# A change to a kernel

A Trainium2 kernel in raw Bass. Each change is traced through the code before it is run; then its result is given, and at the end why.

## The inputs

From the reference program:

~~~python
kernel_name = 'mk_vit_tower_cls_d2_tok_img1024_r4_d69e80'
~~~

The reference program's inputs, by name, type and shape:

~~~text
x: float32 [8, 512, 256, 4]
cls_tok: float32 [1, 1, 256]
L0_tok_weight: float32 [256, 4]
L0_tok_weighted_sum: float32 [256, 256]
L0_attn_sf_w: float32 [256, 256]
L0_attn_sf_b: float32 [256]
L0_attn_mask: float32 [256, 256]
L0_attn_wq: float32 [256, 256]
L0_attn_bq: float32 [256]
L0_attn_wk: float32 [256, 256]
L0_attn_bk: float32 [256]
L0_attn_wv: float32 [256, 256]
L0_attn_bv: float32 [256]
L0_attn_wo: float32 [256, 256]
L0_attn_bo: float32 [256]
L0_attn_ff1_w: float32 [1024, 256]
L0_attn_ff1_b: float32 [1024]
L0_attn_ff2_w: float32 [256, 1024]
L0_attn_ff2_b: float32 [256]
L0_attn_g1: float32 [256]
L0_attn_b1: float32 [256]
L0_attn_g2: float32 [256]
L0_attn_b2: float32 [256]
L0_attn_g3: float32 [256]
L0_attn_b3: float32 [256]
L0_ffn_w_gate: float32 [704, 256]
L0_ffn_w_up: float32 [704, 256]
L0_ffn_w_down: float32 [256, 704]
L1_attn_w_in: float32 [1024, 256]
L1_attn_b_in: float32 [1024]
L1_attn_w_conv: float32 [512, 1, 4]
L1_attn_b_conv: float32 [512]
L1_attn_w_xproj: float32 [32, 512]
L1_attn_w_dt: float32 [16, 512]
L1_attn_b_dt: float32 [16]
L1_attn_w_out: float32 [256, 512]
L1_ffn_W_qkv: float32 [256, 768]
L1_ffn_b_qkv: float32 [768]
L1_ffn_W_gate: float32 [256, 8]
L1_ffn_b_gate: float32 [8]
L1_ffn_W_experts: float32 [8, 256, 256]
L1_ffn_b_experts: float32 [8, 256]
~~~

## The kernel

This version passes the check below. Parts that the changes do not touch are left out, as marked.

~~~python
import concourse.bass as bass
from concourse import mybir
from contextlib import ExitStack
import numpy as np
FP32 = mybir.dt.float32
BF16 = mybir.dt.bfloat16
U32 = mybir.dt.uint32
ALU = mybir.AluOpType
ACT = mybir.ActivationFunctionType
AX = mybir.AxisListType.X
P = 128
B, S, D, DP1 = 8, 512, 256, 4
# ... lines 13 to 15 left out
I4 = 704
BLK = 16
DI, DS, DC = 2 * D, 16, 4
E = 8
TB = S // P
NT = 1 + B * TB
# ... lines 22 to 29 left out
def tiles(eng, peeled=3, tail=0):
    for s in range(peeled):
        yield s, s % 2, s // 2
    with eng.Fori(0, (NT - peeled - tail) // 2) as i:
        yield 2 * i + peeled, 1, i + peeled // 2
        yield 2 * i + peeled + 1, 0, i + peeled // 2 + 1
    for s in range(NT - tail, NT):
        yield s, s % 2, s // 2
def known(s):
    return s if isinstance(s, int) else 9
def past(eng, sem, value):
    if not isinstance(value, int) or value > 0:
        eng.wait_ge(sem, value)
class Chain:
    def __init__(self, eng, sem, base=0):
        self.eng, self.sem, self.base, self.n = eng, sem, base, 0
    def did(self, ins):
        ins.then_inc(self.sem, 1)
        self.n += 1
    def wait(self):
        self.eng.wait_ge(self.sem, self.base + self.n)
    def link(self, ins):
        self.did(ins)
        self.wait()
class Area:
    def __init__(self, nc, name):
        self.nc, self.name, self.ctx, self.used = nc, name, ExitStack(), []
        self.ctx.callback(self.clear)
    def sb(self, name, shape, dt=FP32):
        return self.ctx.enter_context(self.nc.sbuf_tensor(f"{self.name}_{name}", shape, dt))
    def sem(self, name):
        self.used.append(self.nc.alloc_semaphore(f"{self.name}_{name}"))
        return self.used[-1]
# ... lines 63 to 70 left out
def col(env, name, k=0):
    a, n = COLS[name]
    return env.cols[:, a + k:a + k + 1]
class Ahead:
    def __init__(self, region, sem):
        self.region, self.sem, self.at, self.loads = region, sem, 0, []
# ... lines 77 to 90 left out
    def row(self, src):
# ... lines 92 to 94 left out
    def rows(self, src):
# ... lines 96 to 99 left out
    def start(self, sp):
        for dst, src in self.loads:
            sp.dma_start(dst, src).then_inc(self.sem, 16)
    def wait(self, eng):
        eng.wait_ge(self.sem, 16 * len(self.loads))
def load_weight(sp, dst, src, sem):
    sp.dma_start(dst, src.rearrange("(k p) o -> p k o", p=P)).then_inc(sem, 16)
def pass_constants(nc, env, io):
    a = Area(nc, "const")
    with a.ctx:
# ... lines 110 to 113 left out
        def _(sp):
# ... lines 115 to 117 left out
            sp.dma_start(env.h[0:B, 0, :], io["cls_tok"][0].to_broadcast([B, D])).then_inc(s_in, 16)
# ... lines 119 to 126 left out
def pass_tokens(nc, env, io):
    a = Area(nc, "tok")
    KT = DP1 * KD
    ps = env.ps
    with a.ctx:
# ... lines 132 to 137 left out
        bias = a.sb("bias", [P, D])
# ... lines 139 to 143 left out
        mv = a.sb("mv", [P, 2, 2])
        rs = a.sb("rs", [P, 2, 2])
        t1 = a.sb("t1", [P, 4])
        s_w, s_fold, s_bias, s_wr, s_bc = (a.sem(n) for n in ("w", "fold", "bias", "wr", "bc"))
        s_xin = a.sems("xin", 4)
        s_tok0 = a.sem("tok0")
        s_tok, s_h, s_stat, s_rs, s_x0, s_x0b, s_z, s_T, s_zT, s_sf, s_x, c_dve, c_pool = (
            a.sem(n) for n in ("tok", "h", "stat", "rs", "x0", "x0b", "z", "T", "zT", "sf", "x", "c_dve", "c_pool"))
        block = a.block()
        @block.sync
        def _(sp):
            load_weight(sp, wsT[:, :, :], io["wsT"], s_w)
            sp.dma_start(wd[:, :, :], io["wdT"].rearrange("d o -> (d o)").rearrange("(a n) -> a n", a=1)
                         .to_broadcast([P, DP1 * D]).rearrange("p (d o) -> p d o", d=DP1)).then_inc(s_w, 16)
# ... lines 158 to 170 left out
        def _(pe):
# ... lines 172 to 176 left out
            def tok(s, u, n, part):
                if known(s) == 0:
                    return
                pe.wait_ge(s_xin[2 * part + u], 16 * n + 16 * u)
# ... lines 181 to 185 left out
                last.then_inc(s_tok if part else s_tok0, 1)
            def transposes(s, u):
                pe.wait_ge(s_z, s + 1)
# ... lines 189 to 193 left out
                last.then_inc(s_T, 1)
# ... lines 195 to 213 left out
        def _(act):
            def take_zT(s, u):
                act.wait_ge(s_T, s + 1)
# ... lines 217 to 220 left out
            nc.scalar.copy(bias[:, :], ps[:, 6, 0:D]).then_inc(s_bc, 1)
# ... lines 222 to 228 left out
        def _(pool):
            pool.wait_ge(s_bc, 1)
            for s, u, n in tiles(pool):
                ch = Chain(pool, c_pool, 5 * s)
                pool.wait_ge(s_stat, s + 1)
                if known(s) >= 2:
                    pool.wait_ge(s_z, s - 1)
# ... lines 236 to 238 left out
                ch.link(nc.gpsimd.tensor_tensor(t1[:, 1:2], rs[:, u, 0:1], rs[:, u, 0:1], ALU.mult))
                ch.link(nc.gpsimd.tensor_tensor(t1[:, 2:3], t1[:, 1:2], var, ALU.mult))
                ch.link(nc.gpsimd.tensor_tensor(t1[:, 3:4], t1[:, 2:3], env.eps[:, :], ALU.add))
                nc.gpsimd.tensor_tensor(rs[:, u, 1:2], t1[:, 3:4], env.mhalf[:, :], ALU.pow).then_inc(s_rs, 1)
                pool.wait_ge(s_x0, s + 1)
                nc.gpsimd.tensor_tensor(env.x[:, s, :], x0[:, u, :], bias[:, :], ALU.add).then_inc(s_x0b, 1)
        @block.vector
        def _(dve):
# ... lines 247 to 251 left out
            for k in range(KD):
                last = nc.vector.tensor_copy(b_rep[:, k, :], col(env, "b1", k).to_broadcast([P, P]))
# ... lines 254 to 261 left out
            for s, u, n in tiles(dve, 5):
                ch = Chain(dve, c_dve, s)
# ... lines 264 to 266 left out
                nc.vector.memset(env.gap[0:1, :], 0.0)
                nc.vector.bn_aggr(mv[:, u, :], st[:, :]).then_inc(s_stat, 1)
                dve.wait_ge(s_rs, s + 1)
                if known(s) >= 2:
                    dve.wait_ge(s_x0b, s - 1)
                    dve.wait_ge(s_T, s - 1)
                nc.vector.tensor_scalar(x0[:, u, :], env.h[:, s, :], mv[:, u, 0:1], rs[:, u, 0:1],
                                        ALU.subtract, ALU.mult).then_inc(s_x0, 1)
                dve.wait_ge(s_x0, s + 1)
                nc.vector.tensor_scalar(z[:, u, :], x0[:, u, :], rs[:, u, 1:2], None, ALU.mult).then_inc(s_z, 1)
# ... lines 277 to 280 left out
class Norm:
    def __init__(self, nc, env, a):
        self.nc, self.env = nc, env
        self.st = a.sb("st", [P, 2, 6])
        self.mv = a.sb("mv", [P, 2, 2])
        self.rs = a.sb("rs", [P, 2])
        self.ve = a.sb("ve", [P, 2])
        self.z = a.sb("z", [P, 2, D])
        self.s_stat, self.s_rs, self.s_z, self.c_dve, self.c_pool = (
            a.sem(n) for n in ("stat", "rs", "z", "c_ln", "c_rs"))
    def on_pool(self, pool, s, u):
        nc, env = self.nc, self.env
        pool.wait_ge(self.s_stat, s + 1)
        if known(s) >= 2:
            pool.wait_ge(self.s_z, s - 1)
        nc.gpsimd.tensor_tensor(self.ve[:, u:u + 1], self.mv[:, u, 1:2], env.eps[:, :], ALU.add).then_inc(self.c_pool, 1)
        pool.wait_ge(self.c_pool, s + 1)
        nc.gpsimd.tensor_tensor(self.rs[:, u:u + 1], self.ve[:, u:u + 1], env.mhalf[:, :], ALU.pow).then_inc(self.s_rs, 1)
    def stats(self, dve, src, s, u):
        nc, env = self.nc, self.env
        nc.vector.bn_stats(self.st[:, u, :], src).then_inc(self.c_dve, 1)
        dve.wait_ge(self.c_dve, s + 1)
        nc.vector.memset(env.gap[0:1, :], 0.0)
        nc.vector.bn_aggr(self.mv[:, u, :], self.st[:, u, :]).then_inc(self.s_stat, 1)
    def apply(self, dve, src, s, u, s_T):
        dve.wait_ge(self.s_rs, s + 1)
        if known(s) >= 2:
            dve.wait_ge(s_T, s - 1)
        self.nc.vector.tensor_scalar(self.z[:, u, :], src, self.mv[:, u, 0:1], self.rs[:, u:u + 1],
                                     ALU.subtract, ALU.mult).then_inc(self.s_z, 1)
QK_W = 4 * P
def pass_qkv(nc, env, io):
    a = Area(nc, "qkv")
    ps = env.ps
    with a.ctx:
# ... lines 316 to 324 left out
        ln = Norm(nc, env, a)
        s_rep, s_pb, s_bias, s_fold, s_kbd = (a.sem(n) for n in ("rep", "pb", "bias", "fold", "kbd"))
        s_T, s_zT, s_qk, s_v, s_qkf, s_p0, s_rest, s_p1, s_p2, s_va, s_c, s_cls = (
# ... lines 328 to 334 left out
        def _(sp):
# ... lines 336 to 339 left out
            for s, u, n in tiles(sp, 5):
# ... lines 341 to 354 left out
        def _(pe):
            pe.wait_ge(s_rep, 1)
            pre.wait(pe)
# ... lines 358 to 365 left out
            def transposes(s, u):
                pe.wait_ge(ln.s_z, s + 1)
                if known(s) >= 2:
                    pe.wait_ge(s_zT, s - 1)
                for k in range(KD):
                    last = nc.tensor.transpose(ps[:, u, k * P:(k + 1) * P], ln.z[:, u, k * P:(k + 1) * P],
                                               env.ident[:, :])
                last.then_inc(s_T, 1)
# ... lines 374 to 398 left out
            for s, u, n in tiles(pe, 5):
# ... lines 400 to 408 left out
        def _(act):
# ... lines 410 to 413 left out
            def take_zT(s, u):
                act.wait_ge(s_T, s + 1)
# ... lines 416 to 418 left out
            def take_qk(s, u, n):
# ... lines 420 to 426 left out
                for m in range(4):
                    last = nc.scalar.activation(qkf[:, u, m * P:(m + 1) * P], ps[:, 2 + u, m * P:(m + 1) * P],
                                                ACT.Identity, bias=bias_qk[:, m:m + 1])
# ... lines 430 to 435 left out
            def take_class(s, u, n):
# ... lines 437 to 439 left out
                nc.scalar.activation(cls_s[:, u, :], ps[0:NH, 6 + u, 0:P], ACT.Relu).then_inc(s_cls, 1)
            for s, u, n in tiles(act, 5):
# ... lines 442 to 450 left out
        def _(pool):
            def third(s, u):
                pool.wait_ge(s_p1, s + 1)
                nc.gpsimd.tensor_tensor(parts[:, u, 2, :], rest[:, u, :], parts[:, u, 1, :], ALU.subtract)\
                    .then_inc(s_p2, 1)
            for s, u, n in tiles(pool, 5):
                ln.on_pool(pool, s, u)
# ... lines 458 to 462 left out
        def _(dve):
            for k in range(KD):
                last = nc.vector.tensor_copy(b_rep[:, k, :], col(env, "b2", k).to_broadcast([P, P]))
# ... lines 466 to 479 left out
            def split(s, u):
                dve.wait_ge(s_p0, s + 1)
                past(dve, s_p2, s - 1)
                nc.vector.tensor_tensor(rest[:, u, :], qkf[:, u, :], parts[:, u, 0, :], ALU.subtract).then_inc(s_rest, 1)
                dve.wait_ge(s_rest, s + 1)
                nc.vector.tensor_copy(parts[:, u, 1, :], rest[:, u, :]).then_inc(s_p1, 1)
            def value(s, u, n):
# ... lines 487 to 497 left out
            ln.stats(dve, env.x[:, 0, :], 0, 0)
            for s, u, n in tiles(dve, 5, 2):
                ln.apply(dve, env.x[:, s, :], s, u, s_T)
                if known(s) < NT - 1:
                    ln.stats(dve, env.x[:, s + 1, :], s + 1, 1 - u)
                if known(s) >= 2:
# ... lines 504 to 506 left out
                    value(s - 2, u, n - 1)
            for s in (NT - 2, NT - 1):
                split(s, s % 2)
                value(s, s % 2, s // 2)
HG = 4
NG = NH // HG
HALF = NH // 2
PQ = (0, 0, 0, 1, 1, 2)
PK = (0, 1, 2, 0, 1, 0)
def load_half(sp, io, b, half, qs, ks, v, cls_w, sem):
    heads = slice(half * HALF, (half + 1) * HALF)
    for c in range(len(PQ)):
        for m, dst, part in ((half, qs, PQ[c]), (2 + half, ks, PK[c])):
            src = io["qk_parts"][part, m, :, bass.ds(1 + TB * b, TB), :].rearrange("(h d) n t -> d h (n t)", d=HD)
            sp.dma_start(dst[HD * c:HD * (c + 1), :, :], src).then_inc(sem, 16)
# ... lines 522 to 525 left out
def pass_causal(nc, env, io):
    a = Area(nc, "causal")
    ps = env.ps
    R = HD * len(PQ)
    with a.ctx:
        qs = a.sb("qs", [R, 2, HALF, S], BF16)
# ... lines 532 to 546 left out
        s_sc, s_relu, s_p = (a.sems(n, HG) for n in ("sc", "relu", "p"))
# ... lines 548 to 551 left out
        def _(sp):
# ... lines 553 to 556 left out
            for half in range(2):
                load_half(sp, io, 0, half, qs[:, half], ks[:, half], v[:, half], cls_w[:, half, :], s_load[half])
            env.ahead["mlp"].start(sp)
            with sp.Fori(1, B) as b:
                for half in range(2):
                    sp.wait_ge(s_pv, STEPS * (b - 1) + STEPS // 2 * (half + 1))
                    load_half(sp, io, b, half, qs[:, half], ks[:, half], v[:, half], cls_w[:, half, :], s_load[half])
        @block.tensor
        def _(pe):
# ... lines 566 to 573 left out
            def scores(b, g, kt):
                q = STEPS * b + TB * g + kt
                half, hh = g // 2, HG * (g % 2)
                if kt == 0 and g % 2 == 0:
                    pe.wait_ge(s_load[half], 16 * LOADS * (b + 1))
                for j in range(HG):
                    past(pe, s_p[j] if j % 2 else s_relu[j], q)
                    nc.tensor.matmul(ps[:, j, kt * P:S], ks[:, half, hh + j, kt * P:(kt + 1) * P],
                                     qs[:, half, hh + j, kt * P:S], start=True, stop=True).then_inc(s_sc[j], 1)
# ... lines 583 to 586 left out
            def values(b, g, kt):
                q = STEPS * b + TB * g + kt
                half, hh = g // 2, HG * (g % 2)
                bank = 4 + g % 2
                for j in range(HG):
                    pe.wait_ge(s_p[j], q + 1)
                    last = nc.tensor.matmul(ps[2 * HD * j:2 * HD * j + HD + 1, bank, kt * P:S],
                                            v[:, half, kt, (hh + j) * (HD + 1):(hh + j + 1) * (HD + 1)],
# ... lines 595 to 626 left out
        def _(act):
            def weigh(b, g, kt):
                q = STEPS * b + TB * g + kt
                for j in (0, 2):
                    act.wait_ge(s_sc[j], q + 1)
                    past(act, s_pv, q - 1)
                    nc.scalar.activation(w[:, j, kt % 2, 0:S - kt * P], ps[:, j, kt * P:S], ACT.Relu).then_inc(s_relu[j], 1)
# ... lines 634 to 661 left out
        def _(dve):
            ch = Chain(dve, c_dve)
# ... lines 664 to 670 left out
            ch.link(nc.vector.reciprocal(c8[:, 2, :], c8[:, 1, :]))
            ch.link(nc.vector.tensor_tensor(c8[:, 3, :], c8[:, 0, :], c8[:, 2, :], ALU.mult))
            dve.wait_ge(s_w, 64)
            nc.vector.tensor_tensor(env.o[0:B, 0, :].rearrange("p (h d) -> p h d", d=HD),
                                    v0[0:B, :].rearrange("p (h d) -> p h d", d=HD + 1)[:, :, 0:HD],
                                    c8[:, 3, :].rearrange("p (h a) -> p h a", a=1).to_broadcast([B, NH, HD]), ALU.mult)
# ... lines 677 to 687 left out
            def divide(b, g):
# ... lines 689 to 691 left out
                ch = Chain(dve, c_dve, 5 + 2 * n)
                ch.link(nc.vector.tensor_scalar(den[:, 0, :, :], sums[:, :, :, HD:HD + 1].rearrange("p t j d -> p t (j d)"),
                                                1e-9, None, ALU.add))
                ch.link(nc.vector.reciprocal(den[:, 1, :, :], den[:, 0, :, :]))
                for t in range(TB):
                    o = env.o[:, 1 + TB * b + t, HG * HD * g:HG * HD * (g + 1)].rearrange("p (j d) -> p j d", d=HD)
                    last = nc.vector.tensor_tensor(o, sums[:, t, :, 0:HD],
                                                   den[:, 1, t, :].rearrange("p (j a) -> p j a", a=1)
                                                   .to_broadcast([P, HG, HD]), ALU.mult)
# ... lines 701 to 714 left out
MAGIC = 1.5 * 2.0 ** 22
KI = 6
IP = KI * P
class Quantizer:
    def __init__(self, ch, x, val, spacing, small):
        def blocks(v):
            return v.rearrange("p (n k) -> p n k", k=BLK)
        nb = val.shape[-1] // BLK
        self.ch, self.val, self.spacing = ch, val, spacing
        self.x_blocks, self.val_blocks = blocks(x), blocks(val)
        self.top, self.sc, self.ri, self.r1 = (small[:, i, 0:nb] for i in range(4))
        self.each = [v.rearrange("p (n a) -> p n a", a=1).to_broadcast([P, nb, BLK]) for v in (self.ri, self.sc)]
def round_blocks(nc, rows, done):
    for q in rows:
        q.ch.did(nc.vector.tensor_reduce(q.top, q.x_blocks, AX, ALU.max, apply_absolute_value=True))
    for q in rows:
        q.ch.wait()
        q.ch.did(nc.vector.tensor_scalar(q.sc, q.top, 1.0 / 6.0, 1e-12, ALU.mult, ALU.max))
    for q in rows:
        q.ch.wait()
        q.ch.did(nc.vector.reciprocal(q.r1, q.sc))
    for q in rows:
        q.ch.wait()
        q.ch.did(nc.vector.tensor_scalar(q.ri, q.r1, 1.0 - 2.0 ** -23, None, ALU.mult))
    for q in rows:
        q.ch.wait()
        q.ch.did(nc.vector.tensor_tensor(q.val_blocks, q.x_blocks, q.each[0], ALU.mult))
    for q in rows:
        q.ch.wait()
        q.ch.did(nc.vector.tensor_scalar(q.spacing.bitcast(U32), q.val.bitcast(U32), 0x7F800000, None, ALU.bitwise_and))
    for q in rows:
        q.ch.wait()
        q.ch.did(nc.vector.tensor_scalar(q.spacing, q.spacing, 1.0, MAGIC, ALU.max, ALU.mult))
    for q in rows:
        q.ch.wait()
        q.ch.did(nc.vector.tensor_tensor(q.val, q.val, q.spacing, ALU.add))
    for q, sem in zip(rows, done):
# ... lines 752 to 757 stand in the diff
    KF = FF // P
    T_O, T_Z, X2, FA, FB, F2 = range(6)
    with a.ctx:
        pre = env.ahead["mlp"]
        wo, f1, f2, bo, b2 = pre.wo, pre.f1, pre.f2, pre.bo, pre.b2
        b1 = a.sb("b1", [P, KF])
        oT = a.sb("oT", [P, D])
        zT = a.sb("zT", [P, D])
        f = a.sb("f", [P, KF, P])
        os = a.sb("os", [P, 2, D])
        fp4 = env.ahead["fp4"]
        PIECE = 3 * KI * D // (NT - 1)
        wv, wsp = a.sb("wv", [P, PIECE]), a.sb("wsp", [P, PIECE])
        w_small = a.sb("w_small", [P, 4, PIECE // BLK])
        c_w, s_wr = a.sem("c_w"), a.sem("wr")
        ln = Norm(nc, env, a)
        s_b1, s_b1c, s_g, s_os = (a.sem(n) for n in ("b1s", "b1c", "g", "os"))
        s_A, s_oT, s_xb, s_B, s_x2, s_C, s_zT, s_fa, s_fb, s_ra, s_rb, s_F2, s_hx, s_h, c_pool = (
# ... lines 776 to 781 left out
        def _(pe):
            pre.wait(pe)
# ... lines 784 to 802 left out
            def turn_z(s, u):
                pe.wait_ge(ln.s_z, s + 1)
                past(pe, s_zT, s)
                for k in range(KD):
                    last = nc.tensor.transpose(ps[:, T_Z, k * P:(k + 1) * P], ln.z[:, u, k * P:(k + 1) * P],
                                               env.ident[:, :])
                last.then_inc(s_C, 1)
            def up(s):
                pe.wait_ge(s_zT, s + 1)
                for half, bank, free, done in ((0, FA, s_ra, s_fa), (1, FB, s_rb, s_fb)):
                    past(pe, free, s)
                    for m in range(4):
                        for k in range(KD):
                            f0 = (4 * half + m) * P
                            last = nc.tensor.matmul(ps[:, bank, m * P:(m + 1) * P], f1[:, k, f0:f0 + P],
                                                    zT[:, k * P:(k + 1) * P], start=(k == 0), stop=(k == KD - 1))
                    last.then_inc(done, 1)
# ... lines 820 to 827 left out
            for s, u, n in tiles(pe):
# ... lines 829 to 838 left out
        def _(act):
            def relu_a(s):
                act.wait_ge(s_fa, s + 1)
                past(act, s_F2, s)
                for m in range(4):
                    last = nc.scalar.activation(f[:, m, :], ps[:, FA, m * P:(m + 1) * P], ACT.Relu, bias=b1[:, m:m + 1])
                last.then_inc(s_ra, 1)
            act.wait_ge(s_b1c, 1)
            for s, u, n in tiles(act):
# ... lines 848 to 857 left out
        def _(pool):
            pre.wait(pool)
# ... lines 860 to 864 left out
            for s, u, n in tiles(pool, 3, 2):
# ... lines 866 to 868 left out
                ln.on_pool(pool, s, u)
# ... lines 870 to 874 left out
        def _(dve):
# ... lines 876 to 893 left out
            def round_weights(n):
                if isinstance(n, int) and n == 0:
                    fp4.wait(dve)
                piece = fp4.region[:, bass.ds(PIECE * n, PIECE)]
                q = Quantizer(Chain(dve, c_w, RLINKS * n), piece, wv[:, :], wsp[:, :], w_small)
                env.take_wait_dve()
                round_blocks(nc, (q,), (s_wr,))
                dve.wait_ge(s_wr, n + 1)
                nc.vector.tensor_tensor(piece.rearrange("p (n k) -> p n k", k=BLK), q.val_blocks, q.each[1], ALU.mult)
            for s, u, n in tiles(dve):
# ... lines 904 to 908 left out
                dve.wait_ge(s_x2, s + 1)
                env.take_wait_dve()
                ln.stats(dve, env.x[:, s, :], s, u)
                ln.apply(dve, env.x[:, s, :], s, u, s_C)
                if known(s) >= 1:
                    add_h(s - 1)
                    round_weights(s - 1)
            relu_b(NT - 1)
            add_h(NT - 1)
def pass_fp4(nc, env, io):
    a = Area(nc, "fp4")
    ps = env.ps
    GW = I4 // 2
    T_Z, G0, U0, T_H, DN = 0, 1, 3, 5, 7
    with a.ctx:
        pre = env.ahead["fp4"]
        wg = a.sb("wg", [P, KD, IP])
        wu = a.sb("wu", [P, KD, IP])
# ... lines 927 to 940 stand in the diff
        s_wT, s_wc = (a.sem(n) for n in ("wT", "wc"))
# ... lines 942 to 947 stand in the diff
            env.ahead["ssm"].start(sp)
            env.ahead["scan"].start(sp)
        @block.tensor
        def _(pe):
            for n in range(3):
                past(pe, s_wc, n - 1)
                for b in range(KI):
                    for k in range(KD):
                        src = pre.wn[n][:, b, k * P:(k + 1) * P] if n < 2 else pre.wn[n][:, k, b * P:(b + 1) * P]
                        at = b * KD + k
                        last = nc.tensor.transpose(ps[:, 3 * (n % 2) + at // 4, at % 4 * P:(at % 4 + 1) * P], src, env.ident[:, :])
                last.then_inc(s_wT, 1)
            pe.wait_ge(s_wc, 3)
            def turn_z(s):
                pe.wait_ge(s_zq, s + 1)
                past(pe, s_zT, s)
                for k in range(KD):
                    last = nc.tensor.transpose(ps[:, T_Z, k * P:(k + 1) * P], zq[:, k * P:(k + 1) * P], env.ident[:, :])
                last.then_inc(s_T, 1)
            def gate_up(s, part):
# ... lines 968 to 974 stand in the diff
                                                   w[:, k, c:c + GW], start=(k == 0), stop=(k == KD - 1))
                    last.then_inc(s_gu, 1)
            def turn_h(s):
                pe.wait_ge(s_hq, s + 1)
                past(pe, s_hT, s)
                for k in range(KI):
                    last = nc.tensor.transpose(ps[:, T_H + k // 4, k % 4 * P:(k % 4 + 1) * P], hq[:, k * P:(k + 1) * P],
                                               env.ident[:, :])
                last.then_inc(s_TH, 1)
            def down(s):
                pe.wait_ge(s_hT, s + 1)
                past(pe, s_h, s)
                for k in range(KI):
                    last = nc.tensor.matmul(ps[:, DN, 0:D], hT[:, k, :], wd[:, k, :], start=(k == 0), stop=(k == KI - 1))
                last.then_inc(s_dn, 1)
            for s, u, n in tiles(pe, 5):
                turn_z(s)
                if known(s) >= 3:
# ... lines 993 to 996 left out
                gate_up(s, 1)
            for s in range(NT - 3, NT):
                turn_h(s)
                down(s)
        @block.scalar
        def _(act):
            for n in range(3):
                act.wait_ge(s_wT, n + 1)
                for k in range(KD):
                    if n < 2:
                        dst = (wg, wu)[n][:, k, :].rearrange("p (b t) -> p b t", t=P)
                    else:
                        dst = wd[:, :, k * P:(k + 1) * P]
                    src = ps[:, 3 * (n % 2):3 * (n % 2) + 3, :].rearrange("p c (b k t) -> p (c b) k t", k=KD, t=P)[:, :, k, :]
                    last = nc.scalar.copy(dst, src)
                last.then_inc(s_wc, 1)
            def take_hT(s):
                act.wait_ge(s_TH, s + 1)
# ... lines 1015 to 1043 stand in the diff
                nb = val.shape[-1] // BLK
                nc.gpsimd.tensor_tensor(blocks(out), blocks(val[:, u, :]),
                                        small[:, u, 1, :].rearrange("p (n a) -> p n a", a=1).to_broadcast([P, nb, BLK]),
                                        ALU.mult).then_inc(done, 1)
            def scale_z(s, u):
# ... lines 1049 to 1094 stand in the diff
SEQ = 1 + S
A_IN, B_IN, DT_IN, X_IN, Z_IN = range(5)
def pass_ssm_in(nc, env, io):
    a = Area(nc, "ssm")
    ps = env.ps
    X0, Z16, T0, PR = 0, 4, 5, 7
    H = DC - 1
    with a.ctx:
        pre = env.ahead["ssm"]
        w_in, w_pr, b_z = pre.w_in, pre.w_pr, pre.b_z
        zT = a.sb("zT", [P, KD, S])
        xb = a.sb("xb", [P, MI, H + S])
        cv = a.sb("cv", [P, MI, S])
        xs = a.sb("xs", [P, MI, S])
        z16 = a.sb("z16", [DS, S])
        pr = a.sb("pr", [3 * DS, S])
        ln = Norm(nc, env, a)
        s_xb, s_T, s_zT, s_in, s_zin, s_z16, s_cv, s_xs, s_pr, s_prs, c_dve = (
            a.sem(n) for n in ("xb", "T", "zTs", "in", "zin", "z16s", "cvs", "xss", "prs", "prc", "c_dve"))
# ... lines 1114 to 1118 left out
        def _(sp):
            env.ahead["moe"].start(sp)
            def batch(b):
# ... lines 1122 to 1136 left out
                rows = bass.ds(b * DS, DS)
                sp.wait_ge(s_z16, n)
                sp.dma_start(io["ssm"][Z_IN, rows, 1:SEQ], z16[:, :]).then_inc(s_oz, 16)
                sp.wait_ge(s_xs, MI * n)
                sp.dma_start(io["ssm"][X_IN, rows, 1:SEQ], xs[0:DS, 0, :]).then_inc(s_ox, 16)
                sp.wait_ge(s_prs, n)
                sp.dma_start(io["ssm"][0:3, rows, 1:SEQ], pr[:, :]).then_inc(s_op, 16)
# ... lines 1144 to 1152 left out
        def _(pe):
            pre.wait(pe)
            def turn(b):
                w = width(b)
                for t in range(1 if w == B else TB):
                    s = 0 if w == B else 1 + TB * b + t
                    bank = T0 if w == B else T0 + (1 + t) % 2
                    pe.wait_ge(ln.s_z, s + 1)
                    past(pe, s_zT, s - 1)
                    for k in range(KD):
                        last = nc.tensor.transpose(ps[:, bank, k * P:(k + 1) * P],
                                                   ln.z[:, 0 if w == B else (1 + t) % 2, k * P:(k + 1) * P], env.ident[:, :])
                    last.then_inc(s_T, 1)
# ... lines 1166 to 1200 left out
        def _(act):
            pre.wait(act)
            def take_zT(b):
                n = b + 1
                w = width(b)
                for t in range(1 if w == B else TB):
                    s = 0 if w == B else 1 + TB * b + t
                    bank = T0 if w == B else T0 + (1 + t) % 2
                    act.wait_ge(s_T, s + 1)
                    if t == 0:
                        past(act, s_zin, n)
                    nc.scalar.copy(zT[:, :, t * P:(t + 1) * P], ps[:, bank, 0:D].rearrange("p (k t) -> p k t", k=KD))\
                        .then_inc(s_zT, 1)
            def take_in(b):
                n = b + 1
                w = width(b)
                for m in range(MI):
                    act.wait_ge(s_in, MI * n + m + 1)
                    past(act, s_cv, MI * (n - 1) + m + 1)
                    nc.scalar.activation(xb[:, m, H:H + w], ps[:, X0 + m, 0:w], ACT.Identity,
                                         bias=col(env, "b_in", m)).then_inc(s_xb, 1)
                act.wait_ge(s_zin, n + 1)
                past(act, s_oz, 16 * n)
                nc.scalar.activation(z16[:, 0:w], ps[0:DS, Z16, 0:w], ACT.Identity, bias=b_z[:, :]).then_inc(s_z16, 1)
            def silu(b):
                n = b + 1
                w = width(b)
                for m in range(MI):
# ... lines 1229 to 1232 left out
                    nc.scalar.activation(xs[:, m, 0:w], cv[:, m, 0:w], ACT.Silu, bias=col(env, "b_conv", m)).then_inc(s_xs, 1)
# ... lines 1234 to 1255 left out
        def _(pool):
            for s, u, n in tiles(pool):
                ln.on_pool(pool, s, u)
        @block.vector
        def _(dve):
            def norm(b):
                if isinstance(b, int) and b == -1:
                    ln.stats(dve, env.h[:, 0, :], 0, 0)
                    ln.apply(dve, env.h[:, 0, :], 0, 0, s_T)
                    return
                for t in range(TB + 1):
                    s = 1 + TB * b + t
                    if t < TB:
                        ln.stats(dve, env.h[:, s, :], s, (1 + t) % 2)
                    if t:
                        ln.apply(dve, env.h[:, s - 1, :], s - 1, t % 2, s_T)
            def convolve(b):
                n = b + 1
                w = width(b)
                for m in range(MI):
                    ch = Chain(dve, c_dve, 4 + (DC - 1) * (MI * (n - 1) + m)) if w == S else None
# ... lines 1277 to 1283 left out
                    for j in range(1, DC):
                        ins = nc.vector.scalar_tensor_tensor(cv[:, m, :], xb[:, m, j:j + S], wc[j], cv[:, m, :],
# ... lines 1286 to 1293 left out
            ch = Chain(dve, c_dve)
            for m in range(MI):
                ch.did(nc.vector.tensor_copy(xb[:, m, H - 1:H], xb[:, m, H:H + 1]))
            ch.wait()
# ... lines 1298 to 1303 left out
def pass_scan(nc, env, io):
    a = Area(nc, "scan")
    ps = env.ps
    with a.ctx:
# ... lines 1308 to 1322 left out
        def _(act):
            act.wait_ge(s_in, 16)
            pre.wait(act)
            nc.scalar.activation(t[:, ABS, :], x[:, DT_IN, :], ACT.Abs, bias=b_dt[:, :]).then_inc(s_u, 1)
            nc.scalar.activation(t[:, AABS, :], x[:, A_IN, :], ACT.Abs).then_inc(s_u, 1)
            act.wait_ge(s_u, 2)
            nc.scalar.activation(t[:, EX, :], t[:, ABS, :], ACT.Exp, scale=-1.0).then_inc(s_e, 1)
            act.wait_ge(s_e, 1)
            nc.scalar.activation(t[:, LN1, :], t[:, EX, :], ACT.Ln, bias=1.0).then_inc(s_l, 1)
            act.wait_ge(s_m, 1)
            nc.scalar.activation(t[:, AA, :], t[:, M, :], ACT.Exp, scale=-1.0).then_inc(s_a, 1)
# ... lines 1334 to 1351 left out
        def _(dve):
            ch = Chain(dve, c_dve)
            nc.vector.memset(y0[:, :], 0.0)
            pre.wait(dve)
# ... lines 1356 to 1382 left out
def pass_moe(nc, env, io):
    a = Area(nc, "moe")
    ps = env.ps
    T_Z, QK, V, T_C, CS, E0, BE = 0, 1, 2, 3, 4, 5, 7
    with a.ctx:
# ... lines 1388 to 1402 left out
        ln = Norm(nc, env, a)
        s_fold, s_kq, s_kq0, s_half = (a.sem(n) for n in ("fold", "kqs", "kq0", "half"))
        s_T, s_zT, s_g, s_mx, s_ex, s_comb, s_qk, s_v, s_qkf, s_p0, s_rest, s_p1, s_p2, s_va, s_c, s_cs = (
# ... lines 1406 to 1412 left out
        def _(sp):
            for s, u, n in tiles(sp, 5):
# ... lines 1415 to 1423 left out
        def _(pe):
            pe.wait_ge(s_fold, 1)
            def transposes(s, u):
                pe.wait_ge(ln.s_z, s + 1)
                past(pe, s_zT, s)
                for k in range(KD):
                    last = nc.tensor.transpose(ps[:, T_Z, k * P:(k + 1) * P], ln.z[:, u, k * P:(k + 1) * P], env.ident[:, :])
                last.then_inc(s_T, 1)
# ... lines 1432 to 1482 left out
            for s, u, n in tiles(pe, 5):
# ... lines 1484 to 1488 left out
        def _(act):
            act.wait_ge(s_fold, 1)
            def of(s, u, n):
                act.wait_ge(s_mx, s + 1)
                nc.scalar.activation(g[:, u, 1, :], g[:, u, 0, :], ACT.Exp, bias=g1[:, u, 0:1],
# ... lines 1494 to 1502 left out
                for m in range(4):
                    bias = bias_q[:, m:m + 1] if m < 2 else col(env, "bk1", m - 2)
                    last = nc.scalar.activation(qkf[:, u, m * P:(m + 1) * P], ps[:, QK, m * P:(m + 1) * P],
                                                ACT.Identity, bias=bias)
# ... lines 1507 to 1512 left out
            for s, u, n in tiles(act, 5):
                act.wait_ge(s_T, s + 1)
# ... lines 1515 to 1521 left out
        def _(pool):
            def third(s, u):
                pool.wait_ge(s_p1, s + 1)
                nc.gpsimd.tensor_tensor(parts[:, u, 2, :], rest[:, u, :], parts[:, u, 1, :], ALU.subtract)\
                    .then_inc(s_p2, 1)
            for s, u, n in tiles(pool, 5):
                ln.on_pool(pool, s, u)
# ... lines 1529 to 1533 left out
        def _(dve):
            nc.vector.memset(v[:, :, :, :], 1.0)
            pre.wait(dve)
# ... lines 1537 to 1539 left out
            def across(x):
                return x.rearrange("p (a j) -> p a j", a=1).to_broadcast([P, E, E])
            def down(x):
                return x.rearrange("p (i a) -> p i a", a=1).to_broadcast([P, E, E])
            def gate(s, u, n):
                ch = Chain(dve, c_g, GL * s)
                dve.wait_ge(s_v, s + 1)
                ch.link(nc.vector.tensor_tensor(g[:, u, 0, :], ps[:, V, D:D + E], b_g, ALU.add))
                nc.vector.tensor_reduce(g1[:, u, 0:1], g[:, u, 0, :], AX, ALU.max, negate=True).then_inc(s_mx, 1)
# ... lines 1549 to 1552 left out
                if known(s) < NT - 2:
                    ln.stats(dve, env.h[:, s + 2, :], s + 2, u)
                dve.wait_ge(s_ex, s + 1)
                ch.link(nc.vector.reciprocal(g1[:, u, 2:3], g1[:, u, 1:2]))
# ... lines 1557 to 1561 left out
                ch.link(nc.vector.tensor_reduce(rank[:, :], rk[:, 1, :, :], AX, ALU.add))
                ch.link(nc.vector.scalar_tensor_tensor(g[:, u, 3, :], rank[:, :], 1.5, g[:, u, 2, :], ALU.is_lt, ALU.mult))
                dve.sem_inc(s_comb, 1)
            def split(s, u):
                dve.wait_ge(s_p0, s + 1)
                nc.vector.tensor_tensor(rest[:, u, :], qkf[:, u, :], parts[:, u, 0, :], ALU.subtract).then_inc(s_rest, 1)
                dve.wait_ge(s_rest, s + 1)
                nc.vector.tensor_copy(parts[:, u, 1, :], rest[:, u, :]).then_inc(s_p1, 1)
            def keep_class():
# ... lines 1571 to 1573 left out
                for k in range(KD):
                    for w in range(2):
                        for t in range(TB):
                            last = nc.vector.tensor_tensor(
                                kq[:, k, :, w, :].rearrange("p (b t) h -> p b t h", t=TB)[:, :, t, :],
                                env.head_mask[:, k, :].rearrange("p (a h) -> p a h", a=1).to_broadcast([P, B, NH]),
                                env.qk0[:, 2 - 2 * w + k, :].rearrange("p (b a) -> p b a", a=1).to_broadcast([P, B, NH]),
                                ALU.mult)
                last.then_inc(s_kq, 1)
            def add_experts(s, u, pair):
                dve.wait_ge(s_E, 4 * s + pair + 1)
                for e in (2 * pair, 2 * pair + 1):
                    ins = nc.vector.scalar_tensor_tensor(env.h[:, s, :], ps[:, E0 + pair % 2, e % 2 * D:(e % 2 + 1) * D],
# ... lines 1587 to 1593 left out
            def of(s, u, n):
                gate(s, u, n)
                add_experts(s, u, 0)
                if known(s) < NT - 2:
                    ln.apply(dve, env.h[:, s + 2, :], s + 2, u, s_T)
# ... lines 1599 to 1616 left out
class Slot:
    def __init__(self, s, i=None):
        self.s, self.i = s, i
# ... lines 1620 to 1641 left out
def pass_attend(nc, env, io):
    a = Area(nc, "attend")
    ps = env.ps
    R = HD * len(PQ)
    VW = HALF * (HD + 1)
    KR, NR, QR = 0, 32, 64
    CTX, MISC, MX = 4, 5, 6
    with a.ctx:
        qs = env.o.bitcast(BF16)[0:R + 3, 0:NT - 1, :].rearrange("p (a h) t -> p a h t", a=4)
# ... lines 1651 to 1679 left out
        s_msc, s_mx, s_nm, s_A, s_AT, s_np, s_D1, s_P, s_ps, s_B, s_PT, s_C, s_t2, s_D, s_oc, s_oo = (
            a.sem(n) for n in ("msc", "mxs", "nm", "A", "AT", "np", "D1", "P", "pss", "B", "PT", "C", "t2", "D",
                               "ocs", "oo"))
        s_sc, s_p = (a.sems(n, HG) for n in ("sc", "p"))
# ... lines 1684 to 1690 left out
        def _(sp):
# ... lines 1692 to 1694 left out
            def load(b, half, buf):
                for c in range(len(PQ)):
                    for m, dst, part in ((half, qs, PQ[c]), (2 + half, ks, PK[c])):
                        src = io["qk_parts"][part, m, :, bass.ds(1 + TB * b, TB), :].rearrange("(h d) n t -> d h (n t)", d=HD)
                        sp.dma_start(dst[HD * c:HD * (c + 1), buf, :, :], src).then_inc(s_load[buf], 16)
# ... lines 1700 to 1708 left out
            for x in slots(sp, UNITS // 4 - 2):
                if x.has(1):
# ... lines 1711 to 1714 left out
                    for c in range(3):
                        sp.dma_start(qs[R + c:R + c + 1, x.buf(1), :, :], nparts[NR:NR + HALF, c, :]).then_inc(s_nmd[u], 16)
# ... lines 1717 to 1736 left out
        def _(pe):
# ... lines 1738 to 1756 left out
            def scores(x, k, j):
# ... lines 1758 to 1763 left out
                nc.tensor.matmul(ps[:, j, :], ks[:, x.buf(2), HG * g + j, kt * P:(kt + 1) * P],
                                 qs[:, x.buf(2), HG * g + j, :], start=True, stop=True).then_inc(s_sc[j], 1)
# ... lines 1766 to 1839 left out
        def _(act):
# ... lines 1841 to 1844 left out
            for x in slots(act):
                c, u = x.n(1), x.half(1)
                for k in range(STEPS):
# ... lines 1848 to 1864 left out
                    if k == 2 and x.has(1):
# ... lines 1866 to 1870 left out
                        nc.scalar.activation(pc[:, :], turned[KR:KR + HALF, :], ACT.Exp, bias=m1[:, 2:3]).then_inc(s_P, 1)
# ... lines 1872 to 1878 left out
        def _(pool):
            def add(group, parity, b, g):
                pool.wait_ge(s_n, group + 1)
                pool.sem_inc(s_took, 1)
                rows = bass.ds(1 + TB * b, TB)
# ... lines 1884 to 1895 left out
        def _(dve):
# ... lines 1897 to 1910 left out
            def largest(x):
# ... lines 1912 to 1914 left out
                rows = bass.ds(TB * x.b(0), TB)
                at = x.half(0) * HALF
                env.take_wait_dve()
                nc.vector.tensor_tensor(mm[:, :, :], mx[:, :, :], env.cs[:, rows, at:at + HALF], ALU.max).then_inc(c_max, 1)
# ... lines 1919 to 1922 left out
                nc.vector.tensor_copy(side[:, :, KR:KR + HALF], env.cs[:, rows, NH + at:NH + at + HALF]).then_inc(s_nm, 1)
            CL = 5 + 1 + 1
            def parts(x):
# ... lines 1926 to 1930 left out
                minus = turned[NR:NR + HALF, :]
# ... lines 1932 to 1935 left out
                nc.vector.tensor_tensor(p[2], rest, p[1], ALU.subtract).then_inc(s_np, 1)
# ... lines 1937 to 1952 left out
            def class_divide(x):
# ... lines 1954 to 1957 left out
                row = ps[0:1, MISC, 0:VW].rearrange("p (h d) -> p h d", d=HD + 1)
# ... lines 1959 to 1962 left out
            def divide(group, parity):
# ... lines 1964 to 1966 left out
                nc.vector.reciprocal(den[:, :, :], sums[:, :, :, HD:HD + 1].rearrange("p t j d -> p t (j d)")).then_inc(c_div, 1)
# ... lines 1968 to 1973 left out
            for x in slots(dve):
                for k in range(STEPS):
                    if x.has(0):
                        for t in range(TB):
                            dve.wait_ge(s_msc, MAXIMA * x.n(0) + 4 * k + t + 1)
                            nc.vector.tensor_reduce(mx[:, t, k:k + 1], ps[:, MX + t % 2, :], AX, ALU.max).then_inc(s_mx, 1)
# ... lines 1980 to 1999 left out
        env = Lasting()
        env.h = keep.sb("h", [P, NT, D])
        env.x = keep.sb("x", [P, NT, D])
        env.cs = keep.sb("cs", [P, NT - 1, 2 * NH])
        env.o = keep.sb("o", [P, NT, D])
        env.ident = keep.sb("ident", [P, P])
        env.cols = keep.sb("cols", [P, NCOLS])
        env.ones = keep.sb("ones", [P, P])
        env.mhalf = keep.sb("mhalf", [P, 1])
        env.eps = keep.sb("eps", [P, 1])
        env.qk0 = keep.sb("qk0", [P, 4, B])
        env.kbd = keep.sb("kbd", [P, KD, NH])
        env.head_mask = keep.sb("head_mask", [P, KD, NH])
        env.gap = keep.sb("gap", [P, 1])
        env.ps = keep.ctx.enter_context(nc.psum_tensor("ps", [P, 8, 512], FP32))
        env.gap_pool = keep.sb("gap_pool", [P, 1])
# ... lines 2016 to 2019 left out
        env.take_wait_dve, env.take_wait_pool = take_wait_dve, take_wait_pool
        env.early = [keep.sb("early0", [P, 6400]), keep.sb("early1", [P, 5400])]
        env.ahead = {}
# ... lines 2023 to 2046 left out
def kernel(**inputs):
# ... lines 2048 to 2055 left out
    def row(name):
# ... lines 2057 to 2117 left out
~~~

## The check

Each version is built for the chip and then run in the instruction-level simulator with its race detector on. The run must end, and the outputs must be finite and agree with the reference within bounds. A version can fail by a data race, a semaphore race, a deadlock, NaN or inf, wrong values, a read of memory that it has not written, or a refusal by the build. The simulator fills memory that was never written with NaN and refuses most reads of bytes that still belong to an earlier tile.

## Change 1, to the kernel above

~~~diff
--- before.py
+++ after.py
@@ -752,6 +752,39 @@
         q.ch.wait()
         nc.vector.tensor_tensor(q.val, q.val, q.spacing, ALU.subtract).then_inc(sem, 1)
 RLINKS = 8
+class Rounder:
+    def __init__(self, ch, x, val, spacing, gap, small):
+        def blocks(v):
+            return v.rearrange("p (n k) -> p n k", k=BLK)
+        nb = val.shape[-1] // BLK
+        self.ch, self.val, self.spacing, self.gap = ch, val, spacing, gap
+        self.x_blocks, self.val_blocks = blocks(x), blocks(val)
+        self.top, self.sc, self.r1 = (small[:, i, 0:nb] for i in range(3))
+        self.each = self.r1.rearrange("p (n a) -> p n a", a=1).to_broadcast([P, nb, BLK])
+BELOW = 1.0 - 2.0 ** -23
+def normalize_blocks(nc, rows, masked):
+    for q in rows:
+        q.ch.did(nc.vector.tensor_reduce(q.top, q.x_blocks, AX, ALU.max, apply_absolute_value=True))
+    for q in rows:
+        q.ch.wait()
+        q.ch.did(nc.vector.tensor_scalar(q.sc, q.top, 1.0 / 6.0, 1e-12, ALU.mult, ALU.max))
+    for q in rows:
+        q.ch.wait()
+        q.ch.did(nc.vector.reciprocal(q.r1, q.sc))
+    for q in rows:
+        q.ch.wait()
+        q.ch.did(nc.vector.scalar_tensor_tensor(q.val_blocks, q.x_blocks, BELOW, q.each, ALU.mult, ALU.mult))
+    for q, sem in zip(rows, masked):
+        q.ch.wait()
+        nc.vector.tensor_scalar(q.spacing.bitcast(U32), q.val.bitcast(U32), 0x7F800000, None, ALU.bitwise_and).then_inc(sem, 1)
+def snap_blocks(dve, nc, rows, gaps, done):
+    for q, (sem, value) in zip(rows, gaps):
+        dve.wait_ge(sem, value)
+        q.ch.did(nc.vector.scalar_tensor_tensor(q.val, q.gap, MAGIC, q.val, ALU.add, ALU.add))
+    for q, sem in zip(rows, done):
+        q.ch.wait()
+        nc.vector.scalar_tensor_tensor(q.val, q.val, MAGIC, q.gap, ALU.subtract, ALU.subtract).then_inc(sem, 1)
+NLINKS = 5
 def pass_mlp(nc, env, io):
     a = Area(nc, "mlp")
     ps = env.ps
@@ -927,14 +960,18 @@
         wd = a.sb("wd", [P, KI, D])
         zv = a.sb("zv", [P, 2, D])
         zsp = a.sb("zsp", [P, 2, D])
+        z = a.sb("zn", [P, 2, D])
+        nm = a.sb("nm", [P, 2])
+        nb = a.sb("nb", [P, 2])
+        minus = a.sb("minus", [P, 2])
         z_small = a.sb("z_small", [P, 2, 4, D // BLK])
         hv = a.sb("hv", [P, 2, I4])
         hsp = a.sb("hsp", [P, 2, I4])
         h_small = a.sb("h_small", [P, 2, 4, I4 // BLK])
         zq = a.sb("zq", [P, D])
         zT = a.sb("zT", [P, D])
-        sg, su, hh = (env.o[:, n * KI:(n + 1) * KI, :].rearrange("p k d -> p (k d)")[:, 0:2 * I4]
-                      .rearrange("p (u f) -> p u f", u=2) for n in range(3))
+        sg, hh, hgap, zgap = (env.o[:, n * KI:(n + 1) * KI, :].rearrange("p k d -> p (k d)")[:, 0:2 * f]
+                              .rearrange("p (u f) -> p u f", u=2) for n, f in enumerate((I4, I4, I4, D)))
         hq = a.sb("hq", [P, IP])
         hT = a.sb("hT", [P, KI, P])
         ln = Norm(nc, env, a)
@@ -942,6 +979,8 @@
         s_zq, s_T, s_zT, s_gu, s_sg, s_hh, s_hq, s_TH, s_hT, s_dn, s_h, s_zr, s_hr, c_z, c_h = (
             a.sem(n) for n in ("zq", "T", "zTs", "gu", "sgs", "hhs", "hqs", "TH", "hTs", "dn", "hs", "zr", "hr",
                                "c_z", "c_h"))
+        s_rs, s_z, s_zm, s_hm, s_zg, s_hg, c_rs, s_minus, s_free = (
+            a.sem(n) for n in ("rsd", "zn", "zm", "hm", "zg", "hg", "c_rsd", "minus", "free"))
         block = a.block()
         @block.sync
         def _(sp):
@@ -968,7 +1007,7 @@
                 if part == 0:
                     pe.wait_ge(s_zT, s + 1)
                 for i, bank, w in ((0, G0, wg), (1, G0 + 1, wg)) if part == 0 else ((2, U0, wu), (3, U0 + 1, wu)):
-                    past(pe, s_sg, 4 * s - 3 + i)
+                    past(pe, *((s_sg, 2 * s - 1 + i) if part == 0 else (s_hh, 2 * s - 3 + i)))
                     c = i % 2 * GW
                     for k in range(KD):
                         last = nc.tensor.matmul(ps[:, bank, 0:GW], zT[:, k * P:(k + 1) * P],
@@ -1015,29 +1054,52 @@
                 past(act, s_dn, s)
                 nc.scalar.copy(hT[:, 0:4, :], ps[:, T_H, :].rearrange("p (k t) -> p k t", t=P))
                 nc.scalar.copy(hT[:, 4:KI, :], ps[:, T_H + 1, 0:2 * P].rearrange("p (k t) -> p k t", t=P)).then_inc(s_hT, 1)
-            for s, u, n in tiles(act, 5):
+            def apply(s, u):
+                act.wait_ge(s_rs, s + 1)
+                past(act, s_zr, s - 1)
+                nc.scalar.activation(z[:, u, :], env.h[:, s, :], ACT.Identity, bias=nb[:, u:u + 1],
+                                     scale=ln.rs[:, u:u + 1]).then_inc(s_z, 1)
+            def gaps_h(s, u):
+                act.wait_ge(s_hm, s + 1)
+                nc.scalar.activation(hgap[:, u, :], hsp[:, u, :], ACT.Relu, bias=minus[:, 0:1], scale=MAGIC).then_inc(s_hg, 1)
+            def gaps_z(s, u):
+                act.wait_ge(s_zm, s + 1)
+                nc.scalar.activation(zgap[:, u, :], zsp[:, u, :], ACT.Relu, bias=minus[:, 0:1], scale=MAGIC).then_inc(s_zg, 1)
+            act.wait_ge(s_minus, 1)
+            apply(0, 0)
+            for s, u, n in tiles(act, 5, 2):
+                if known(s) >= 3:
+                    gaps_h(s - 3, 1 - u)
+                gaps_z(s, u)
+                if known(s) < NT - 1:
+                    apply(s + 1, 1 - u)
                 act.wait_ge(s_T, s + 1)
                 past(act, s_gu, 4 * s)
                 nc.scalar.copy(zT[:, :], ps[:, T_Z, 0:D]).then_inc(s_zT, 1)
                 if known(s) >= 3:
                     take_hT(s - 3)
-                for i, (bank, dst, fn) in enumerate(((G0, sg, ACT.Silu), (G0 + 1, sg, ACT.Silu),
-                                                     (U0, su, ACT.Identity), (U0 + 1, su, ACT.Identity))):
+                past(act, s_hh, 2 * s - 2)
+                for i in range(2):
                     act.wait_ge(s_gu, 4 * s + i + 1)
-                    if i == 0:
-                        past(act, s_hh, s - 1)
-                    c = i % 2 * GW
-                    nc.scalar.activation(dst[:, u, c:c + GW], ps[:, bank, 0:GW], fn).then_inc(s_sg, 1)
+                    c = i * GW
+                    nc.scalar.activation(sg[:, u, c:c + GW], ps[:, G0 + i, 0:GW], ACT.Silu).then_inc(s_sg, 1)
             for s in range(NT - 3, NT):
+                gaps_h(s, s % 2)
                 take_hT(s)
         @block.gpsimd
         def _(pool):
             def blocks(v):
                 return v.rearrange("p (n k) -> p n k", k=BLK)
-            def product(s, u):
-                pool.wait_ge(s_sg, 4 * s + 4)
-                past(pool, s_hr, s - 1)
-                nc.gpsimd.tensor_tensor(hh[:, u, :], sg[:, u, :], su[:, u, :], ALU.mult).then_inc(s_hh, 1)
+            def statistics(s, u):
+                pool.wait_ge(ln.s_stat, s + 1)
+                past(pool, s_z, s - 1)
+                pool.wait_ge(s_minus, 1)
+                nc.gpsimd.tensor_tensor(ln.ve[:, u:u + 1], ln.mv[:, u, 1:2], env.eps[:, :], ALU.add)
+                nc.gpsimd.tensor_tensor(nm[:, u:u + 1], ln.mv[:, u, 0:1], minus[:, 1:2], ALU.mult).then_inc(c_rs, 1)
+                pool.wait_ge(c_rs, 2 * s + 1)
+                nc.gpsimd.tensor_tensor(ln.rs[:, u:u + 1], ln.ve[:, u:u + 1], env.mhalf[:, :], ALU.pow).then_inc(c_rs, 1)
+                pool.wait_ge(c_rs, 2 * s + 2)
+                nc.gpsimd.tensor_tensor(nb[:, u:u + 1], nm[:, u:u + 1], ln.rs[:, u:u + 1], ALU.mult).then_inc(s_rs, 1)
             def scale(s, u, rounded, val, small, free, out, done):
                 pool.wait_ge(rounded, s + 1)
                 past(pool, free, s)
@@ -1049,46 +1111,59 @@
                 scale(s, u, s_zr, zv, z_small, s_T, zq[:, :], s_zq)
             def scale_h(s, u):
                 scale(s, u, s_hr, hv, h_small, s_TH, hq[:, 0:I4], s_hq)
-            ln.on_pool(pool, 0, 0)
+            statistics(0, 0)
             for s, u, n in tiles(pool, 5, 2):
                 if known(s) < NT - 1:
-                    ln.on_pool(pool, s + 1, 1 - u)
-                if known(s) >= 2:
-                    product(s - 2, u)
+                    statistics(s + 1, 1 - u)
                 scale_z(s, u)
                 if known(s) >= 3:
                     scale_h(s - 3, 1 - u)
             for s in range(NT - 3, NT):
-                if s > NT - 3:
-                    product(s, s % 2)
                 scale_h(s, s % 2)
         @block.vector
         def _(dve):
             nc.vector.memset(hq[:, I4:IP], 0.0)
+            nc.vector.memset(minus[:, 0:1], -MAGIC)
+            nc.vector.memset(minus[:, 1:2], -1.0).then_inc(s_minus, 1)
             def row_z(s, u):
-                dve.wait_ge(ln.s_z, s + 1)
+                dve.wait_ge(s_z, s + 1)
                 past(dve, s_zq, s - 1)
-                return Quantizer(Chain(dve, c_z, RLINKS * s), ln.z[:, u, :], zv[:, u, :], zsp[:, u, :], z_small[:, u])
+                return Rounder(Chain(dve, c_z, NLINKS * s), z[:, u, :], zv[:, u, :], zsp[:, u, :], zgap[:, u, :], z_small[:, u])
             def row_h(s, u):
-                dve.wait_ge(s_hh, s + 1)
+                dve.wait_ge(s_hh, 2 * s + 2)
                 past(dve, s_hq, s - 1)
-                return Quantizer(Chain(dve, c_h, RLINKS * s), hh[:, u, :], hv[:, u, :], hsp[:, u, :], h_small[:, u])
+                return Rounder(Chain(dve, c_h, NLINKS * s), hh[:, u, :], hv[:, u, :], hsp[:, u, :], hgap[:, u, :], h_small[:, u])
+            def product(s, u):
+                for i in range(2):
+                    dve.wait_ge(s_gu, 4 * s + 3 + i)
+                    if i == 0:
+                        dve.wait_ge(s_sg, 2 * s + 2)
+                    c = i * GW
+                    nc.vector.tensor_tensor(hh[:, u, c:c + GW], ps[:, U0 + i, 0:GW], sg[:, u, c:c + GW], ALU.mult).then_inc(s_hh, 1)
             def add_h(s):
                 dve.wait_ge(s_dn, s + 1)
                 nc.vector.tensor_tensor(env.h[:, s, :], ps[:, DN, 0:D], env.h[:, s, :], ALU.add).then_inc(s_h, 1)
             ln.stats(dve, env.h[:, 0, :], 0, 0)
             for s, u, n in tiles(dve, 5, 2):
-                ln.apply(dve, env.h[:, s, :], s, u, s_T)
                 if known(s) < NT - 1:
+                    if known(s) >= 1:
+                        dve.wait_ge(s_rs, s)
                     ln.stats(dve, env.h[:, s + 1, :], s + 1, 1 - u)
-                if known(s) >= 3:
-                    round_blocks(nc, (row_h(s - 3, 1 - u), row_z(s, u)), (s_hr, s_zr))
-                else:
-                    round_blocks(nc, (row_z(s, u),), (s_zr,))
+                rows = [(row_h(s - 3, 1 - u), s_hm, (s_hg, s - 2), s_hr)] if known(s) >= 3 else []
+                rows.append((row_z(s, u), s_zm, (s_zg, s + 1), s_zr))
+                qs, masked, gaps, done = zip(*rows)
+                normalize_blocks(nc, qs, masked)
+                if known(s) >= 2:
+                    product(s - 2, u)
+                snap_blocks(dve, nc, qs, gaps, done)
                 if known(s) >= 4:
                     add_h(s - 4)
             for s in range(NT - 3, NT):
-                round_blocks(nc, (row_h(s, s % 2),), (s_hr,))
+                row = (row_h(s, s % 2),)
+                normalize_blocks(nc, row, (s_hm,))
+                if s < NT - 1:
+                    product(s + 1, (s + 1) % 2)
+                snap_blocks(dve, nc, row, ((s_hg, s + 1),), (s_hr,))
                 add_h(s - 1)
             add_h(NT - 1)
 MI = DI // P
~~~

### Trace

**Step 1. Inventory.**
- Hunk 1 adds `Rounder`, `normalize_blocks`, `snap_blocks`, `NLINKS = 5`.
- Hunk 2 adds tiles `zn` [P,2,D], `nm`, `nb`, `minus` [P,2]. It drops `su` and carves `sg, hh, hgap, zgap` from `env.o` rows 0-23 (formerly 0-17).
- Hunk 3 adds nine semaphores; `s_free` is never used.
- Hunk 4 changes the PE free-bank waits for banks 1-4.
- Hunk 5 moves normalisation and gap computation to ScalarE. It keeps only Silu in the drain and splits the loop as (5, 2).
- Hunk 6 replaces `ln.on_pool` and Pool's `product` with `statistics`.
- Hunk 7 gives VectorE `product`, the new rounding order and a new tail.

**Step 2. Rounding arithmetic.** Does the relu form equal the old max form? `hgap` = relu(M·sp − M), which is M·(max(sp,1) − 1), and 0 for sp below 1 or zero. The first snap gives (gap + M) + val = M·max(sp,1) + val, the old sum. |val| stays just below 6, so sp is at most 4. For sp = 4 the sum is near 1.5·2^24 and a multiple of 2. Subtracting M leaves about 1.125·2^24, still exact, and subtracting 3M is exact. For sp = 2 both differences are exact too. `BELOW` now multiplies x rather than the reciprocal, which differs by rounding only. z becomes h·rs − mean·rs, also a rounding-level change; a rare grid flip is small. The scale Pool reads is `small[:, u, 1, :]`, and `Rounder` keeps `sc` at index 1.

**Step 3. Chain counts.** `normalize_blocks` calls `did` four times and `snap_blocks` once, which is 5 = `NLINKS`. The mask and final subtraction use their own semaphores. Row s starts at 5s and waits 5s+1 to 5s+5. Each read after write has a wait; the gap reads follow `dve.wait_ge(sem, value)`. For row s-3 the value is s-2, matching increment number s-2 of `s_hg`.

**Step 4. Statistics.** `ve` is written without an increment, and the pow reads it after `c_rs >= 2s+1`, which comes from the `nm` instruction. Can `nm` complete with `ve` unfinished? The Trainium skill's GPSIMD page says each core starts N+1 after finishing its share of N, and a wait on an instruction's semaphore covers all cores. Every operand stays on its own partitions, so `nm`'s completion covers `ve`. Values: statistics(0) waits 1 and 2; statistics(1) waits 3 and 4; statistics(32) waits 65 and 66. `minus` is guarded by `s_minus`, set by the second of two in-order memsets. The overwrite of `rs[u]`, `nb[u]` waits `s_z >= s-1`, meaning apply(s-2) has read them. `mv[1-u]` is rewritten by stats(s+1) after `dve.wait_ge(s_rs, s)`, so statistics(s-1) is over. At s=0 there is no earlier reader, and at s=1 the wait is 1.

**Step 5. z and gap buffers.** apply(s) writes `z[u]` after `s_zr >= s-1`, so row s-2 is finished. gaps_z(s) overwrites `zgap[u]`, last read by the final snap of s-2. `gaps_z` itself holds no direct wait on that snap, so the chain is followed: that snap increments `s_zr`, Pool then increments `s_zq`, `row_z(s)` waits `s_zq >= s-1`, and the mask increments `s_zm`, which ScalarE waits for. That is ordered. `hgap` has the same path through `s_hr`, `s_hq`, `s_hm`. The next mask write of `hsp[u]` follows the `s_hg` wait that proves the earlier gap read finished.

**Step 6. PSUM banks.** Gate banks: silu i of tile s-1 makes `s_sg` = 2(s-1)+i+1 = 2s-1+i, the awaited value. Up banks: i=2 waits 2s-1 and i=3 waits 2s on `s_hh`, exactly product(s-1) halves 0 and 1. Product waits `s_gu >= 4s+3+i`, the group that fills its bank. VectorE reads bank 3 while PE may write bank 4, and these are separate banks. The tensor_tensor has one PSUM input and one SBUF input, which the Trainium skill's PSUM page permits.

**Step 7. sg and hh.** Silu(s) waits `s_hh >= 2s-2`, the end of product(s-2), last reader of `sg[u]`. Product's wait `s_sg >= 2s+2` covers both halves. `hh[u]` is rewritten by product(s-2) in iteration s; its previous reader, row s-4, ran in iteration s-1 on VectorE with its chain waited. `row_h(s)` waits `2*s+2`, both halves.

**Step 8. Deadlock, middle trip s=10.** VectorE: stats(11) needs `s_rs` 10, from Pool iteration 8. `row_h(7)` needs product(7), done in iteration 9. `row_z(10)` needs apply(10), ScalarE iteration 9. Product(8) needs gate_up(8,1), which needs product(7). Snap needs gaps_h(7) and gaps_z(10), which open ScalarE iteration 10. ScalarE then waits `s_gu >= 40`: gate_up(9,1) needs product(8), issued before snap(10). No cycle. The apply(11) in between needs statistics(11), fed by stats(11) at the top of VectorE iteration 10, and Pool iteration 9's scale_h(6), fed by iteration 9. PE lines 993-996 are left out; their visible counterparts turn_h(7) and down(7) need snap(10), then take_hT(7). ScalarE reaches take_hT(7) after gaps and before Silu. That closes on the printed waits.

**Step 9. First trips and tail.** At s=0, ScalarE does apply(0), gaps_z(0), apply(1); VectorE masks row 0 and snaps. Product(0) comes at s=2 and unlocks gate_up(1,1), before ScalarE's `s_gu >= 8` at s=2. Loops (5, 2) give 13 pairs, 5 to 30, then 31 and 32. After iteration 32 products reach 30. Tail s=30: row_h(30) needs 62, present; product(31) needs `s_gu` 128, unlocked by product(30). s=31: product(32) needs 132, unlocked by product(31). ScalarE alternates gaps_h(30), take_hT(30), gaps_h(31), matching VectorE's snap(30), add_h(29), mask(31), product(32), snap(31), add_h(30). add_h covers 0-28, 29-31 and 32. No tile is missed.

**Step 10. Space, names, operands.** A 1408-element view fits a 1536-element slice; row 23 is below 33. Growth is about 2 KiB and leaves several KiB by a rough total. Semaphore `zn` and tensor `zn` share a string, as `rs` already does inside `Norm`. The local `nb` in `scale` shadows the tensor `nb` only inside `scale`, so `statistics` still uses the tensor. ScalarE takes [P,1] bias and scale. Whether the ssm and scan prefetch regions touch `env.o` rows 18-23 is left out.

**Step 11. Weighing.** No fault emerged. The riskiest new access is ScalarE's write of `hgap`/`zgap`, with no direct wait on the last snap in `gaps_h` or `gaps_z`; their waits on `s_hm` and `s_zm`, which VectorE's masks raise after that snap, close it. The residual risks are the unseen prefetch regions and the unsignalled `ve` write. The forecast is that the version should pass.

Verdict before the run: it passes the check (chance of passing: 84 in 100).

### Result

The version passed the check. It also gave the right result on a Trainium2 chip.

## Why change 1 passed

A near version deadlocked:

~~~text
DeadlockException: Deadlock detected!
simulate(): machine quiescent with 21 timeline(s) still parked — deadlock:
  Core 0: DVE waits for an instruction of its own.
  The program has branches, so an instruction said to be still to come may never run.
  Core 0: DVE is stuck at I-4971 (EventSemaphore, just before kernel.py:767): fp4_hhs (Sem118) is 62 and must be >= 64. DVE I-4983 (TensorTensor, kernel.py:1142) would add 1, but comes 7 instructions after this wait, on the same engine; 3 more instructions would add to it.
[cut]
~~~

From that version to this one:

~~~diff
--- before.py
+++ after.py
@@ -1162,6 +1162,6 @@
                 row = (row_h(s, s % 2),)
                 normalize_blocks(nc, row, (s_hm,))
-                if s > NT - 3:
-                    product(s, s % 2)
+                if s < NT - 1:
+                    product(s + 1, (s + 1) % 2)
                 snap_blocks(dve, nc, row, ((s_hg, s + 1),), (s_hr,))
                 add_h(s - 1)
~~~

The easiest place to break is VectorE's tail. `row_h(s)` blocks VectorE until `s_hh` reaches 2s+2, and since `product` moved from Pool to VectorE, only VectorE raises `s_hh`. Each product must therefore be issued before the row that needs it.

NT is 33. The main loop ends with product(30), leaving `s_hh` at 62. Tail s=30 needs 62. Then `if s < NT - 1: product(s + 1, (s + 1) % 2)` raises it to 64 before `row_h(31)`, and to 66 before `row_h(32)`.

The near version called `product(s, s % 2)` under `s > NT - 3`, after `row_h(s)`. At s=31 it waited for 64 while product(31) stood behind that wait. The message says exactly this: `fp4_hhs` is 62, must be at least 64, and the adding TensorTensor comes 7 instructions later on the same engine. The 3 further adders are product(31)'s second half and the two of product(32).

PE also agrees: product(31) waits for `s_gu` 127 and 128. Gate_up(31, 1) needs `s_hh` 61 and 62, already given by product(30).

The rule comes from the code and the message: an engine's wait cannot be met by an increment that the same engine issues after it.

The trace in hindsight. The forecast was right. Step 9 decided it: it counted products to 30 after the loop, row_h(30) at 62, and product(31) and product(32) issued one tail trip ahead.

Step 1 is false in "Hunk 7 gives VectorE": the diff has six hunks; the fifth holds the ScalarE part and the start of Pool's, the sixth the rest of Pool's and VectorE's.

Step 10's "leaves several KiB by a rough total" was a guess; the printed growth is 2048 bytes for `zn` plus three [P, 2] tiles, and the total cannot be formed. Step 8 leaned on left-out PE lines. The pass settles that the build found space, that the unseen prefetch caused no failure on this run, and that the unsignalled `ve` write drew no race; the right chip result agrees.

To carry over. When a producer moves onto the engine that also waits for its semaphore, recount the peeled and tail trips: every increment must be issued before the wait that needs it, not only in the steady loop.
